# Three shared raw-weight buffers, filled ahead during the attention phases, replace the per-phase weight staging

A Trainium2 kernel in raw Bass, reviewed for correctness before it was run.

## The reference

~~~python
import numpy as np
import jax
import jax.numpy as jnp
def _softmax(x, axis=-1):
    return jax.nn.softmax(x, axis=axis)
def _gelu(x):
    return jax.nn.gelu(x, approximate=True)
def _silu(x):
    return jax.nn.silu(x)
def _sigmoid(x):
    return jax.nn.sigmoid(x)
def _layernorm(x, axis=-1, eps=1e-05):
    m = jnp.mean(x, axis=axis, keepdims=True)
    v = jnp.var(x, axis=axis, keepdims=True)
    return (x - m) / jnp.sqrt(v + eps)
def _scatter_add(tgt, idx, src, axis=0):
    return tgt.at[idx].add(src)
def _segment_sum(src, seg, n):
    return jax.ops.segment_sum(src, seg, n)
kernel_name = 'mk_decoder_postln_d1_seqx_r2_c735e5'
def setup_inputs(seed: int=0):
    np.random.seed(seed)
    _w = jnp.asarray
    def _rec_inputs():
        import jax
        import jax.numpy as jnp
        _rk = jax.random.key(seed)
        x = 7.22e-05 + 1 * jax.random.normal(jax.random.fold_in(_rk, 1), (16, 224, 512), jnp.float32)
        _lenS = 224 - jax.random.randint(jax.random.fold_in(_rk, 7), (16,), 0, max(1, 224 // 4) + 1, jnp.int32)
        _lenS2 = 750 - jax.random.randint(jax.random.fold_in(_rk, 8), (16,), 0, max(1, 750 // 4) + 1, jnp.int32)
        _ctx_1024P = jax.random.normal(jax.random.fold_in(_rk, 11), (16, 16, 512), jnp.float32)
        _ctx_1024c = jax.random.dirichlet(jax.random.fold_in(_rk, 511), 0.3 * jnp.ones((16,), jnp.float32), (16, 750))
        _ctx_1024t = jnp.einsum('bsk,bkd->bsd', _ctx_1024c, _ctx_1024P)
        _ctx_1024t = _ctx_1024t * jax.lax.rsqrt(jnp.mean(jnp.square(_ctx_1024t)) + 1e-12) * 0.953939
        ctx_1024 = 4.13588e-05 + 0.999923 * (_ctx_1024t + 0.3 * jax.random.normal(jax.random.fold_in(_rk, 611), (16, 750, 512), jnp.float32))
        return (x, ctx_1024)
    x, ctx_1024 = _rec_inputs()
    def _L0_attn_setup():
        import jax, jax.numpy as jnp
        import numpy as np
        B, T, EMB, HEADS = (4, 1024, 512, 16)
        CHUNK = EMB // HEADS
        key = jax.random.key(seed)
        kx, kq, kk, kv, ku = jax.random.split(key, 5)
        s = CHUNK ** (-0.5)
        return {'x': jax.random.normal(kx, (B, T, EMB), jnp.float32), 'Wq': jax.random.normal(kq, (CHUNK, CHUNK), jnp.float32) * s, 'Wk': jax.random.normal(kk, (CHUNK, CHUNK), jnp.float32) * s, 'Wv': jax.random.normal(kv, (CHUNK, CHUNK), jnp.float32) * s, 'Wu': jax.random.normal(ku, (EMB, EMB), jnp.float32) * EMB ** (-0.5), 'bu': jnp.zeros((EMB,), jnp.float32)}
    _L0_attn_all = _L0_attn_setup()
    _L0_attn_in = {k: v for k, v in _L0_attn_all.items() if k in ('Wq', 'Wk', 'Wv', 'Wu', 'bu')}
    del _L0_attn_all
    def _L0_xattn_setup():
        import jax, jax.numpy as jnp
        import numpy as np
        B, SQ, SK, D = (4, 1024, 1024, 512)
        key = jax.random.key(seed)
        ks = jax.random.split(key, 8)
        s = 1.0 / np.sqrt(D)
        return {'input_seq': jax.random.normal(ks[0], (B, SQ, D), jnp.float32), 'condition_seq': jax.random.normal(ks[1], (B, SK, D), jnp.float32), 'Wq': jax.random.normal(ks[2], (D, D), jnp.float32) * s, 'bq': jnp.zeros((D,), jnp.float32), 'Wk': jax.random.normal(ks[3], (D, D), jnp.float32) * s, 'bk': jnp.zeros((D,), jnp.float32), 'Wv': jax.random.normal(ks[4], (D, D), jnp.float32) * s, 'bv': jnp.zeros((D,), jnp.float32)}
    _L0_xattn_all = _L0_xattn_setup()
    _L0_xattn_in = {k: v for k, v in _L0_xattn_all.items() if k in ('Wq', 'bq', 'Wk', 'bk', 'Wv', 'bv')}
    del _L0_xattn_all
    def _L0_ffn_setup():
        import jax, jax.numpy as jnp
        import numpy as np
        from jax import lax
        T, B, I, M, O = (128, 64, 512, 512, 512)
        def _xavier(key, shape):
            fan_out, fan_in = shape
            limit = float(np.sqrt(6.0 / (fan_in + fan_out)))
            return jax.random.uniform(key, shape, jnp.float32, -limit, limit)
        key = jax.random.key(seed)
        ks = jax.random.split(key, 9)
        x = jax.random.normal(ks[0], (T, B, I), jnp.float32)
        return {'x': x, 'wf': _xavier(ks[1], (M, I)), 'uf': _xavier(ks[2], (M, M)), 'bf': jnp.zeros((M,), jnp.float32), 'wi': _xavier(ks[3], (M, I)), 'ui': _xavier(ks[4], (M, M)), 'bi': jnp.zeros((M,), jnp.float32), 'wc': _xavier(ks[5], (M, I)), 'uc': _xavier(ks[6], (M, M)), 'bc': jnp.zeros((M,), jnp.float32), 'wo': _xavier(ks[7], (O, I)), 'uo': _xavier(ks[8], (O, M)), 'bo': jnp.zeros((O,), jnp.float32), 'in_c': jnp.zeros((M,), jnp.float32)}
    _L0_ffn_all = _L0_ffn_setup()
    _L0_ffn_in = {k: v for k, v in _L0_ffn_all.items() if k in ('wf', 'uf', 'bf', 'wi', 'ui', 'bi', 'wc', 'uc', 'bc', 'wo', 'uo', 'bo', 'in_c')}
    del _L0_ffn_all
    return {'x': x, 'ctx_1024': ctx_1024, 'L0_attn_Wq': _L0_attn_in['Wq'], 'L0_attn_Wk': _L0_attn_in['Wk'], 'L0_attn_Wv': _L0_attn_in['Wv'], 'L0_attn_Wu': _L0_attn_in['Wu'], 'L0_attn_bu': _L0_attn_in['bu'], 'L0_xattn_Wq': _L0_xattn_in['Wq'], 'L0_xattn_bq': _L0_xattn_in['bq'], 'L0_xattn_Wk': _L0_xattn_in['Wk'], 'L0_xattn_bk': _L0_xattn_in['bk'], 'L0_xattn_Wv': _L0_xattn_in['Wv'], 'L0_xattn_bv': _L0_xattn_in['bv'], 'L0_ffn_wf': _L0_ffn_in['wf'], 'L0_ffn_uf': _L0_ffn_in['uf'], 'L0_ffn_bf': _L0_ffn_in['bf'], 'L0_ffn_wi': _L0_ffn_in['wi'], 'L0_ffn_ui': _L0_ffn_in['ui'], 'L0_ffn_bi': _L0_ffn_in['bi'], 'L0_ffn_wc': _L0_ffn_in['wc'], 'L0_ffn_uc': _L0_ffn_in['uc'], 'L0_ffn_bc': _L0_ffn_in['bc'], 'L0_ffn_wo': _L0_ffn_in['wo'], 'L0_ffn_uo': _L0_ffn_in['uo'], 'L0_ffn_bo': _L0_ffn_in['bo'], 'L0_ffn_in_c': _L0_ffn_in['in_c']}
def reference(x, ctx_1024, L0_attn_Wq, L0_attn_Wk, L0_attn_Wv, L0_attn_Wu, L0_attn_bu, L0_xattn_Wq, L0_xattn_bq, L0_xattn_Wk, L0_xattn_bk, L0_xattn_Wv, L0_xattn_bv, L0_ffn_wf, L0_ffn_uf, L0_ffn_bf, L0_ffn_wi, L0_ffn_ui, L0_ffn_bi, L0_ffn_wc, L0_ffn_uc, L0_ffn_bc, L0_ffn_wo, L0_ffn_uo, L0_ffn_bo, L0_ffn_in_c):
    import jax
    import jax.numpy as jnp
    def _L0_attn_ref(x, Wq, Wk, Wv, Wu, bu):
        import jax, jax.numpy as jnp
        import numpy as np
        B, T, EMB, HEADS = (4, 1024, 512, 16)
        CHUNK = EMB // HEADS
        b, t, d = x.shape
        h = HEADS
        c = d // h
        xh = x.reshape(b, t, h, c)
        scale = d ** (-0.25)
        q = jnp.einsum('bthc,oc->btho', xh, Wq) * scale
        k = jnp.einsum('bthc,oc->btho', xh, Wk) * scale
        v = jnp.einsum('bthc,oc->btho', xh, Wv)
        scores = jnp.einsum('bihc,bjhc->bhij', q, k)
        i = jnp.arange(t)[:, None]
        j = jnp.arange(t)[None, :]
        scores = jnp.where(j > i, -jnp.inf, scores)
        attn = jax.nn.softmax(scores, axis=-1)
        y = jnp.einsum('bhij,bjhc->bihc', attn, v).reshape(b, t, d)
        return y @ Wu.T + bu
    def _L0_xattn_ref(input_seq, condition_seq, Wq, bq, Wk, bk, Wv, bv):
        import jax, jax.numpy as jnp
        import numpy as np
        B, SQ, SK, D = (4, 1024, 1024, 512)
        q = jnp.einsum('bsd,ed->bse', input_seq, Wq) + bq
        k = jnp.einsum('btd,ed->bte', condition_seq, Wk) + bk
        v = jnp.einsum('btd,ed->bte', condition_seq, Wv) + bv
        scores = jnp.einsum('bse,bte->bst', q, k)
        attn = jax.nn.softmax(scores, axis=-1)
        attended = jnp.einsum('bst,bte->bse', attn, v)
        return attended
    def _L0_ffn_ref(x, wf, uf, bf, wi, ui, bi, wc, uc, bc, wo, uo, bo, in_c):
        import jax, jax.numpy as jnp
        import numpy as np
        from jax import lax
        T, B, I, M, O = (128, 64, 512, 512, 512)
        def _xavier(key, shape):
            fan_out, fan_in = shape
            limit = float(np.sqrt(6.0 / (fan_in + fan_out)))
            return jax.random.uniform(key, shape, jnp.float32, -limit, limit)
        batch = x.shape[1]
        c0 = jnp.broadcast_to(in_c, (batch, in_c.shape[0]))
        def step(c, xt):
            ft = jax.nn.sigmoid(xt @ wf.T + c @ uf.T + bf)
            it = jax.nn.sigmoid(xt @ wi.T + c @ ui.T + bi)
            gt = jnp.tanh(xt @ wc.T + c @ uc.T + bc)
            c = ft * c + it * gt
            return (c, None)
        c_final, _ = lax.scan(step, c0, x)
        h = jnp.tanh(jnp.einsum('tbi,oi->tbo', x, wo) + c_final @ uo.T + bo)
        return h
    x = _layernorm(x + _L0_attn_ref(x, L0_attn_Wq, L0_attn_Wk, L0_attn_Wv, L0_attn_Wu, L0_attn_bu), axis=-1)
    x = _layernorm(x + _L0_xattn_ref(x, ctx_1024, L0_xattn_Wq, L0_xattn_bq, L0_xattn_Wk, L0_xattn_bk, L0_xattn_Wv, L0_xattn_bv), axis=-1)
    x = _layernorm(x + _L0_ffn_ref(x, L0_ffn_wf, L0_ffn_uf, L0_ffn_bf, L0_ffn_wi, L0_ffn_ui, L0_ffn_bi, L0_ffn_wc, L0_ffn_uc, L0_ffn_bc, L0_ffn_wo, L0_ffn_uo, L0_ffn_bo, L0_ffn_in_c), axis=-1)
    return x
_drawn_inputs = setup_inputs
def setup_inputs(seed=0):
    import zlib
    import numpy as np
    out = dict(_drawn_inputs(seed))
    spreads = {'L0_attn_bu': (0.0, 0.1),
     'L0_xattn_bq': (0.0, 0.1),
     'L0_xattn_bk': (0.0, 0.8),
     'L0_xattn_bv': (0.0, 0.1),
     'L0_ffn_bf': (0.0, 0.707),
     'L0_ffn_bi': (0.0, 0.691),
     'L0_ffn_bc': (0.0, 0.1),
     'L0_ffn_bo': (0.0, 0.1),
     'L0_ffn_in_c': (0.0, 0.8)}
    factors = {}
    for name, (base, spread) in spreads.items():
        noise = np.random.default_rng([zlib.crc32(name.encode()), seed]).standard_normal(out[name].shape)
        drawn = base * np.exp(spread * noise) if base else spread * noise
        out[name] = jnp.asarray(drawn.astype(out[name].dtype))
    for name, factor in factors.items():
        out[name] = (out[name] * factor).astype(out[name].dtype)
    return out
~~~

## The kernel before

This version passed the check below.

Parts that the change does not touch are left out, as marked.

~~~python
from contextlib import ExitStack
import numpy as np
import concourse.bass as bass
from concourse import mybir
F32 = mybir.dt.float32
F32R = mybir.dt.float32r
BF16 = mybir.dt.bfloat16
ALU = mybir.AluOpType
ACT = mybir.ActivationFunctionType
AX = mybir.AxisListType
B, T, D = 16, 224, 512
H, C = 16, 32
TC = 2
R = T // TC
KC = D // 128
TX = 750
XC, XR = 6, 125
XH = TX // 2
G = 4
NG = H // G
NEG = -1.0e30
EPS = 1e-5
def wait(eng, sem, value):
    if not (isinstance(value, int) and value <= 0):
        eng.wait_ge(sem, value)
def within(n, end):
    return not isinstance(n, int) or 0 <= n < end
def self_attention(nc, io, x1):
    with ExitStack() as ctx:
        def sb(name, shape, dt=F32):
            return ctx.enter_context(nc.sbuf_tensor("a_" + name, shape, dt))
        def sem(name):
            return ctx.enter_context(nc.semaphore("a_" + name))
        identity = sb("identity", [128, 128])
        identity_b = sb("identity_b", [R, R], BF16)
        mask = sb("mask", [R, G, R], BF16)
        wq3 = sb("wq3", [C, 3, C])
# ... lines 38 to 73 left out
        ps_s = ctx.enter_context(nc.psum_tensor("a_ps_s", [128, 3, 512], F32))
        ps_t = ctx.enter_context(nc.psum_tensor("a_ps_t", [128, 3, 512], F32))
        ps_y = ctx.enter_context(nc.psum_tensor("a_ps_y", [128, 2, 512], F32))
# ... lines 77 to 113 left out
        STEPS = B * NG
        block = ctx.enter_context(nc.Block())
        @block.sync
        def _(sp):
            for j in range(3):
                sp.dma_start(wq3[:, j, :], io["wq"]).then_inc(w_in, 16)
                sp.dma_start(wk3[:, j, :], io["wk"]).then_inc(w_in, 16)
            sp.dma_start(wu_raw[:], io["wu_t"].rearrange("(k p) e -> p k e", p=128)).then_inc(w_in, 16)
            sp.wait_ge(const_ready, 1)
            for g in range(G):
                sp.dma_start(wv_diag[C * g:C * g + C, C * g:C * g + C], io["wv"]).then_inc(diag_in, 16)
            sp.dma_start(bu_all[:], io["bu"].rearrange("(a d) -> a d", a=1).to_broadcast((R, D))).then_inc(bu_in, 16)
            def loads(b, g):
# ... lines 127 to 144 left out
                             .rearrange("(c p) d -> p c d", p=R)).then_inc(v_in[g], 16)
            def residual_input(b):
                sp.dma_start(xres[:], io["x"][b].rearrange("(c p) d -> p c d", p=R)).then_inc(res_in, 16)
            def store(b):
                sp.wait_ge(xn_done, TC * (b + 1))
                sp.dma_start(x1[b].rearrange("(c p) d -> p c d", p=R), xn[:]).then_inc(stored, 16)
            for b in range(3):
                for g in range(NG):
                    loads(b, g)
            with sp.Fori(3, B) as b:
                for g in range(NG):
                    loads(b, g)
            values(B - 1, 2)
            values(B - 1, 3)
            sp.wait_ge(r_done, TC * (B - 1))
            residual_input(B - 1)
            for b in range(B - 3, B):
                store(b)
            sp.wait_ge(stored, 16 * B)
        @block.tensor
        def _(pe):
            pe.wait_ge(const_ready, 5)
            pe.wait_ge(w_in, 7 * 16)
            pe.wait_ge(diag_in, 4 * 16)
            pe.matmul(ps_y[0:3 * C, 0, 0:3 * C], wq3[:, :, :], wk3[:, :, :], start=True, stop=True).then_inc(prep_mm, 1)
# ... lines 170 to 269 left out
        def _(act):
            act.wait_ge(prep_mm, 1)
            act.activation(a_f[:], ps_y[0:3 * C, 0, 0:3 * C], ACT.Copy, scale=float(D) ** -0.5).then_inc(prep_act, 1)
            act.wait_ge(prep_act, 1)
            act.activation(a_stack[:], a_f[:], ACT.Copy).then_inc(prep_act, 1)
            for k in range(KC):
                act.wait_ge(prep_mm, 2 + k)
                act.activation(w_hi[:, k, :], ps_s[:, k % 2, :], ACT.Copy).then_inc(prep_act, 1)
            act.wait_ge(const_ready, 5)
            act.activation(identity_r[:], identity[0:R, 0:R], ACT.Copy).then_inc(prep_act, 1)
            act.wait_ge(bu_in, 16)
            act.activation(bu_hi[:], bu_all[:], ACT.Copy).then_inc(prep_act, 1)
            def exp(n, g, banks):
                if not within(n, STEPS):
# ... lines 284 to 293 left out
            def pth(n, g):
# ... lines 295 to 297 left out
                for half in range(2):
                    wait(act, t_done, 3 * n + half + 1)
                    act.activation(pt0_hi[:, g % 2, 2 * half:2 * half + 2, :], ps_t[0:R, half, 0:2 * T], ACT.Copy).then_inc(pth_done, 1)
                wait(act, t_done, 3 * (n + 1))
                act.activation(pt1_hi[:, g % 2, :, :], ps_t[0:R, 2, 0:G * R], ACT.Copy).then_inc(pth_done, 1)
            def yh(n, g, b):
                if not within(n, STEPS):
# ... lines 305 to 312 left out
            def zh(n, g):
# ... lines 314 to 316 left out
                for half in range(2):
                    wait(act, z_done, 2 * n + half + 1)
                    act.activation(zs[:, g % 2, 2 * half:2 * half + 2, :], ps_y[0:3 * C, half, 0:2 * T], ACT.Copy).then_inc(zh_done, 1)
            zh(0, 0)
            zh(1, 1)
# ... lines 322 to 339 left out
        def _(dve):
            dve.wait_ge(prep_act, 2)
            dve.tensor_tensor(a_stack[2 * C:3 * C, :], a_f[2 * C:3 * C, :], a_stack[2 * C:3 * C, :], ALU.subtract).then_inc(prep_dve, 1)
            for k in range(KC):
                dve.wait_ge(prep_act, 3 + k)
                dve.tensor_tensor(w_lo[:, k, :], ps_s[:, k % 2, :], w_hi[:, k, :], ALU.subtract).then_inc(prep_dve, 1)
            dve.wait_ge(prep_act, 4 + KC)
            dve.tensor_tensor(bu_lo[:], bu_all[:], bu_hi[:], ALU.subtract).then_inc(prep_dve, 1)
            def xh(n, g, b):
                if not within(n, STEPS):
# ... lines 350 to 376 left out
            def ptl(n, g, banks):
                if not within(n, STEPS):
                    return
                for bank in banks:
# ... lines 381 to 384 left out
                    else:
                        hi, lo = (pt[:, g % 2, :, :] for pt in (pt1_hi, pt1_lo))
                        src = ps_t[0:R, 2, 0:G * R]
                    dve.tensor_tensor(lo, src, hi, ALU.subtract).then_inc(ptl_done, 1)
            def yl(n, g, half):
                if not within(n, STEPS):
# ... lines 391 to 396 left out
            def zl(n, g):
                if not within(n, STEPS):
                    return
                for half in range(2):
                    wait(dve, zh_done, 2 * n + half + 1)
                    low = zs[2 * C:3 * C, g % 2, 2 * half:2 * half + 2, :]
                    dve.tensor_tensor(low, ps_y[2 * C:3 * C, half, 0:2 * T], low, ALU.subtract).then_inc(zl_done, 1)
            def residual(b):
                if not within(b, B):
# ... lines 406 to 462 left out
        def _(pool):
            pool.memset(wv_diag[:], 0.0).then_inc(const_ready, 1)
            pool.memset(identity[:], 1.0).then_inc(const_ready, 1)
            pool.memset(mask[:], 0.0).then_inc(const_ready, 1)
            pool.memset(mhalf[:], -0.5).then_inc(const_ready, 1)
            pool.wait_ge(const_ready, 4)
            pool.affine_select(out=identity[:], in_=identity[:], compare_op=ALU.is_equal, fill=0.0, base=0,
# ... lines 470 to 472 left out
            pool.wait_ge(prep_id, 2)
            pool.tensor_copy(identity_b[:], identity[0:R, 0:R]).then_inc(const_ready, 1)
            def xl(n, g):
                if not within(n, STEPS):
# ... lines 477 to 480 left out
                low = xs[C:2 * C, g, :, :]
                pool.tensor_tensor(low, xs_raw[C:2 * C, g, :, :], low, ALU.subtract).then_inc(xl_done, 1)
            def vl(n, g):
                if not within(n, STEPS):
# ... lines 485 to 498 left out
            def power(b):
# ... lines 500 to 502 left out
                wait(pool, xn_done, TC * b)
                pool.tensor_tensor(rstd[:], veps[:], mhalf[:], ALU.pow).then_inc(rstd_done, 1)
                wait(pool, rstd_done, b + 1)
            xl(0, 0)
# ... lines 507 to 514 left out
                    xl(n + 3, (g + 3) % NG)
                    vl(n - 2, (g - 2) % NG)
            for b in range(3):
                steps(b)
            with pool.Fori(3, B - 1) as b:
                steps(b)
            steps(B - 1)
            steps(B)
            power(B - 1)
def split_weights(nc, name, plan):
    with ExitStack() as ctx:
        raw = [ctx.enter_context(nc.sbuf_tensor(f"{name}_raw{i}", [128, KC, D], F32)) for i in range(2)]
        landed = [ctx.enter_context(nc.semaphore(f"{name}_landed{i}")) for i in range(2)]
        rounded = ctx.enter_context(nc.semaphore(f"{name}_rounded"))
        split = ctx.enter_context(nc.semaphore(f"{name}_split"))
        block = ctx.enter_context(nc.Block())
        @block.sync
        def _(sp):
            for i, (dram, _, _) in enumerate(plan):
                wait(sp, split, i - 1)
                sp.dma_start(raw[i % 2][:], dram.rearrange("(k p) e -> p k e", p=128)).then_inc(landed[i % 2], 16)
        @block.scalar
        def _(act):
            for i, (_, hi, _) in enumerate(plan):
                act.wait_ge(landed[i % 2], 16 * (i // 2 + 1))
                act.activation(hi[:], raw[i % 2][:], ACT.Copy).then_inc(rounded, 1)
        @block.vector
        def _(dve):
            for i, (_, hi, lo) in enumerate(plan):
                dve.wait_ge(rounded, i + 1)
                dve.tensor_tensor(lo[:], raw[i % 2][:], hi[:], ALU.subtract).then_inc(split, 1)
def cross_attention(nc, io, x1, x2):
    with ExitStack() as ctx:
        def sb(name, shape, dt=F32):
            return ctx.enter_context(nc.sbuf_tensor("x_" + name, shape, dt))
        def sem(name):
            return ctx.enter_context(nc.semaphore("x_" + name))
        identity = sb("identity", [128, 128])
        m_hi = sb("m_hi", [128, KC, D], F32R)
        m_lo = sb("m_lo", [128, KC, D], F32R)
        wv_hi = sb("wv_hi", [128, KC, D], F32R)
        wv_lo = sb("wv_lo", [128, KC, D], F32R)
        zbias = sb("zbias", [128, KC])
        kbias = sb("kbias", [R, D])
        qk_bias = sb("qk_bias", [R, 1])
        bv_all = sb("bv_all", [R, D])
        mhalf = sb("mhalf", [R, TC, 1])
        split_weights(nc, "x_wv", [(io["xwv_t"], wv_hi, wv_lo)])
        weight_products(nc, io, identity, m_hi, m_lo, zbias, kbias, qk_bias, bv_all, mhalf)
        x1_raw = sb("x1_raw", [R, TC, D])
        x1b = sb("x1b", [R, 2, TC, D])
        x1t_hi = sb("x1t_hi", [128, KC, T], F32R)
        x1t_lo = sb("x1t_lo", [128, KC, T], F32R)
        zt_hi = sb("zt_hi", [128, KC, T], F32R)
        zt_lo = sb("zt_lo", [128, KC, T], F32R)
        ct_raw = sb("ct_raw", [128, KC, TX])
        ct_hi = sb("ct_hi", [128, KC, TX + 2], F32R)
        ct_lo = sb("ct_lo", [128, KC, TX + 2], F32R)
# ... lines 573 to 594 left out
        ps_s = ctx.enter_context(nc.psum_tensor("x_ps_s", [128, 4, 512], F32))
        ps_g = ctx.enter_context(nc.psum_tensor("x_ps_g", [128, 2, 512], F32))
        ps_h = ctx.enter_context(nc.psum_tensor("x_ps_h", [128, 2, 512], F32))
# ... lines 598 to 638 left out
        def _(sp):
            def loads(b):
                wait(sp, x1b_done, b)
                wait(sp, x1t_done, b)
                wait(sp, rowbias_done, b)
                sp.dma_start(x1_raw[:], x1[b].rearrange("(c p) d -> p c d", p=R)).then_inc(x1_in, 16)
                wait(sp, ctl_done, KC * b)
                sp.dma_start(ct_raw[:], io["ct"][b].rearrange("(k p) t -> p k t", p=128)).then_inc(ct_in, 16)
                if within(b - 3, B):
                    store(b - 3)
                wait(sp, cxl_done, XC * b)
                sp.dma_start(cx_raw[:], io["cx"][b].rearrange("(c p) d -> p c d", p=XR)).then_inc(cx_in, 16)
            def store(b):
                sp.wait_ge(xn_done, TC * (b + 1))
                sp.dma_start(x2[b].rearrange("(c p) d -> p c d", p=R), xn[:]).then_inc(stored, 16)
            for b in range(3):
                loads(b)
            with sp.Fori(3, B) as b:
                loads(b)
            for b in range(B - 3, B):
                store(b)
            sp.wait_ge(stored, 16 * B)
        @block.tensor
        def _(pe):
            pe.wait_ge(pad_done, 2)
            def x1_turn(b):
                wait(pe, x1_in, 16 * (b + 1))
                wait(pe, otl_done, b - 1)
                for k in range(KC):
                    for c in range(TC):
                        mm = pe.transpose(ps_g[:, k // 2, (k % 2) * T + c * R:(k % 2) * T + c * R + R],
                                          x1_raw[:, c, 128 * k:128 * k + 128], identity[0:R, 0:R])
                mm.then_inc(x1t_done, 1)
            def p_turn(b):
# ... lines 673 to 744 left out
        def _(act):
            def x1th(b):
                wait(act, x1t_done, b + 1)
                wait(act, zt_done, b)
                act.activation(x1t_hi[:, 0:2, :], ps_g[:, 0, 0:2 * T], ACT.Copy)
                act.activation(x1t_hi[:, 2:4, :], ps_g[:, 1, 0:2 * T], ACT.Copy).then_inc(x1th_done, 1)
            def cth(b):
                wait(act, ct_in, 16 * (b + 1))
                wait(act, s_done, TC * b)
                for k in range(KC):
                    act.activation(ct_hi[:, k, 0:TX], ct_raw[:, k, :], ACT.Copy).then_inc(cth_done, 1)
            def pth(b):
                wait(act, pt_done, b + 1)
# ... lines 758 to 767 left out
            def oth(b):
                wait(act, ot_done, b + 1)
                wait(act, out_done, b)
                act.activation(ot_hi[:, 0:2, :], ps_g[:, 0, 0:2 * T], ACT.Copy)
                act.activation(ot_hi[:, 2:4, :], ps_g[:, 1, 0:2 * T], ACT.Copy).then_inc(oth_done, 1)
            def cxh(b):
                wait(act, cx_in, 16 * (b + 1))
                wait(act, ot_done, b)
                for j in range(XC):
                    act.activation(cx_hi[:, j, :], cx_raw[:, j, :], ACT.Copy).then_inc(cxh_done, 1)
            def exp(b):
                wait(act, pt_done, b)
# ... lines 780 to 802 left out
        def _(dve):
            def x1tl(b):
                wait(dve, x1th_done, b + 1)
                dve.tensor_tensor(x1t_lo[:, 0:2, :], ps_g[:, 0, 0:2 * T], x1t_hi[:, 0:2, :], ALU.subtract)
                dve.tensor_tensor(x1t_lo[:, 2:4, :], ps_g[:, 1, 0:2 * T], x1t_hi[:, 2:4, :], ALU.subtract).then_inc(x1tl_done, 1)
            def row_bias(b):
                for c in range(TC):
# ... lines 810 to 813 left out
                wait(dve, shift_done, TC * b)
                dve.tensor_scalar(rowbias[:], rowdot[:], qk_bias[:, 0:1], None, ALU.add).then_inc(rowbias_done, 1)
            def ptl(b):
                wait(dve, pth_done, b + 1)
# ... lines 818 to 827 left out
            def otl(b):
                wait(dve, oth_done, b + 1)
                dve.tensor_tensor(ot_lo[:, 0:2, :], ps_g[:, 0, 0:2 * T], ot_hi[:, 0:2, :], ALU.subtract)
                dve.tensor_tensor(ot_lo[:, 2:4, :], ps_g[:, 1, 0:2 * T], ot_hi[:, 2:4, :], ALU.subtract).then_inc(otl_done, 1)
            def row_max(b):
                wait(dve, rowbias_done, b + 1)
# ... lines 834 to 897 left out
        def _(pool):
# ... lines 899 to 905 left out
            def ctl(b):
                for k in range(KC):
                    wait(pool, cth_done, KC * b + k + 1)
                    pool.tensor_tensor(ct_lo[:, k, 0:TX], ct_raw[:, k, :], ct_hi[:, k, 0:TX], ALU.subtract).then_inc(ctl_done, 1)
            def cxl(b):
                for j in range(XC):
                    wait(pool, cxh_done, XC * b + j + 1)
                    pool.tensor_tensor(cx_lo[:, j, :], cx_raw[:, j, :], cx_hi[:, j, :], ALU.subtract).then_inc(cxl_done, 1)
            def power(b):
                wait(pool, veps_done, b + 1)
                wait(pool, xn_done, TC * b)
                pool.tensor_tensor(rstd[:], veps[:], mhalf[:], ALU.pow).then_inc(rstd_done, 1)
            def step(b, odd):
                if within(b, B):
# ... lines 920 to 923 left out
                if within(b, B):
                    cxl(b)
            for b in range(4):
                step(b, b % 2)
            with pool.Fori(2, B // 2) as i:
                for odd in range(2):
                    step(2 * i + odd, odd)
            for b in range(B, B + 2):
                step(b, b % 2)
def weight_products(nc, io, identity, m_hi, m_lo, zbias, kbias, qk_bias, bv_all, mhalf):
    with ExitStack() as ctx:
        wq = ctx.enter_context(nc.sbuf_tensor("xp_wq", [128, KC, D], F32))
        wk = ctx.enter_context(nc.sbuf_tensor("xp_wk", [128, KC, D], F32))
        bq = ctx.enter_context(nc.sbuf_tensor("xp_bq", [128, KC, 1], F32))
        bk = ctx.enter_context(nc.sbuf_tensor("xp_bk", [128, KC, 1], F32))
        bk_all = ctx.enter_context(nc.sbuf_tensor("xp_bk_all", [128, KC, R], F32))
        ones = ctx.enter_context(nc.sbuf_tensor("xp_ones", [128, R], F32))
        ps = ctx.enter_context(nc.psum_tensor("xp_ps", [128, 8, 512], F32))
        w_in = ctx.enter_context(nc.semaphore("xp_w_in"))
        made = ctx.enter_context(nc.semaphore("xp_made"))
        spread = ctx.enter_context(nc.semaphore("xp_spread"))
        mm_done = ctx.enter_context(nc.semaphore("xp_mm_done"))
        hi_done = ctx.enter_context(nc.semaphore("xp_hi_done"))
        lo_done = ctx.enter_context(nc.semaphore("xp_lo_done"))
        block = ctx.enter_context(nc.Block())
        @block.sync
        def _(sp):
            sp.dma_start(wq[:], io["xwq"].rearrange("(k p) e -> p k e", p=128)).then_inc(w_in, 16)
            sp.dma_start(wk[:], io["xwk"].rearrange("(k p) e -> p k e", p=128)).then_inc(w_in, 16)
            sp.dma_start(bv_all[:], io["xbv"].rearrange("(a d) -> a d", a=1).to_broadcast((R, D))).then_inc(w_in, 16)
            with nc.allow_non_contiguous_dma(reason="biases by partition"):
                sp.dma_start(bq[:], io["xbq"].rearrange("(k p a) -> p k a", p=128, a=1)).then_inc(w_in, 16)
                sp.dma_start(bk[:], io["xbk"].rearrange("(k p a) -> p k a", p=128, a=1)).then_inc(w_in, 16)
            sp.wait_ge(w_in, 80)
        @block.gpsimd
        def _(pool):
            pool.memset(identity[:], 1.0).then_inc(made, 1)
            pool.memset(mhalf[:], -0.5).then_inc(made, 1)
            pool.memset(ones[:], 1.0).then_inc(made, 1)
            pool.wait_ge(made, 3)
            pool.affine_select(out=identity[:], in_=identity[:], compare_op=ALU.is_equal, fill=0.0, base=0,
                               pattern=[[-1, 128]], channel_multiplier=1).then_inc(made, 1)
        @block.vector
        def _(dve):
            dve.wait_ge(made, 3)
            dve.wait_ge(w_in, 80)
            for k in range(KC):
                dve.tensor_scalar(bk_all[:, k, :], ones[:], bk[:, k, :], None, ALU.mult).then_inc(spread, 1)
            for dk in range(KC):
                dve.wait_ge(hi_done, dk + 1)
                dve.tensor_tensor(m_lo[:, dk, :], ps[:, dk, :], m_hi[:, dk, :], ALU.subtract).then_inc(lo_done, 1)
            dve.wait_ge(mm_done, KC + 1)
            dve.tensor_copy(zbias[:], ps[:, 4, 0:KC])
            dve.tensor_copy(kbias[:], ps[0:R, 5, :])
            dve.tensor_copy(qk_bias[:], ps[0:R, 6, 0:1]).then_inc(lo_done, 1)
        @block.scalar
        def _(act):
            for dk in range(KC):
                act.wait_ge(mm_done, dk + 1)
                act.activation(m_hi[:, dk, :], ps[:, dk, :], ACT.Copy).then_inc(hi_done, 1)
        @block.tensor
        def _(pe):
            pe.wait_ge(w_in, 80)
            for dk in range(KC):
                for k in range(KC):
                    mm = pe.matmul(ps[:, dk, :], wq[:, k, 128 * dk:128 * dk + 128], wk[:, k, :], start=(k == 0), stop=(k == KC - 1))
                mm.then_inc(mm_done, 1)
            pe.wait_ge(spread, KC)
            for ck in range(KC):
                for k in range(KC):
                    pe.matmul(ps[:, 4, ck:ck + 1], wk[:, k, 128 * ck:128 * ck + 128], bq[:, k, :], start=(k == 0), stop=(k == KC - 1))
            for k in range(KC):
                pe.matmul(ps[0:R, 5, :], bk_all[:, k, :], wq[:, k, :], start=(k == 0), stop=(k == KC - 1))
            for k in range(KC):
                mm = pe.matmul(ps[0:R, 6, 0:1], bk_all[:, k, :], bq[:, k, :], start=(k == 0), stop=(k == KC - 1))
            mm.then_inc(mm_done, 1)
def feed_forward(nc, io, x2, out):
    with ExitStack() as ctx:
        c_hi = ctx.enter_context(nc.sbuf_tensor("f_c_hi", [128, KC, T], F32R))
        c_lo = ctx.enter_context(nc.sbuf_tensor("f_c_lo", [128, KC, T], F32R))
        identity = ctx.enter_context(nc.sbuf_tensor("f_identity", [128, 128], F32))
        wo, uo = (tuple(ctx.enter_context(nc.sbuf_tensor(f"f_{n}_{part}", [128, KC, D], F32R)) for part in ("hi", "lo"))
                  for n in ("wo", "uo"))
        recurrence(nc, io, x2, identity, c_hi, c_lo, wo, uo)
        output_gate(nc, io, x2, out, identity, c_hi, c_lo, wo, uo)
def recurrence(nc, io, x2, identity, c_hi, c_lo, wo, uo):
    GATES = ("f", "i", "c")
    HC = KC // 2
    with ExitStack() as ctx:
        def sb(name, shape, dt=F32):
            return ctx.enter_context(nc.sbuf_tensor("f_" + name, shape, dt))
        def sem(name):
            return ctx.enter_context(nc.semaphore("f_" + name))
        w = {n: (sb(n + "_hi", [128, KC, D], F32R), sb(n + "_lo", [128, KC, D], F32R))
             for n in ("wf", "wi", "wc", "uf", "ui", "uc")}
        w_raw = [sb(f"w_raw{i}", [128, KC, D]) for i in range(3)]
        plan = [(io[n + "_t"], *w[n]) for n in w] + [(io["uo_t"], *uo), (io["wo_t"], *wo)]
        bias = sb("bias", [128, 3, KC])
        bias_raw = sb("bias_raw", [128, 3, KC])
        c0 = sb("c0", [128, KC])
        x2_raw = sb("x2_raw", [R, TC, D])
        xt_hi = sb("xt_hi", [128, KC, T], F32R)
        xt_lo = sb("xt_lo", [128, KC, T], F32R)
        gate = sb("gate", [128, 3, KC, T])
        keep = sb("keep", [128, KC, T])
        fresh = sb("fresh", [128, KC, T])
        c = sb("c", [128, KC, T])
        ps_gate = ctx.enter_context(nc.psum_tensor("f_ps_gate", [128, 6, 512], F32))
        ps_x = ctx.enter_context(nc.psum_tensor("f_ps_x", [128, 2, 512], F32))
        made = sem("made")
        w_in = [sem(f"w_in{i}") for i in range(3)]
        w_rounded = sem("w_rounded")
        w_split = sem("w_split")
        b_in = sem("b_in")
        bias_done = sem("bias_done")
        x2_in = sem("x2_in")
        xt_done = sem("xt_done")
        xth_done = sem("xth_done")
        xtl_done = sem("xtl_done")
        xpart_done = sem("xpart_done")
# ... lines 1044 to 1051 left out
        cl_done = sem("cl_done")
        block = ctx.enter_context(nc.Block())
        def region(bank, k):
            return ps_gate[:, bank, k * T:k * T + T]
        @block.sync
        def _(sp):
            def load(b):
                wait(sp, xt_done, b)
                sp.dma_start(x2_raw[:], x2[b].rearrange("(c p) d -> p c d", p=R)).then_inc(x2_in, 16)
            load(0)
            for i in range(3):
                sp.dma_start(w_raw[i][:], plan[i][0].rearrange("(k p) e -> p k e", p=128)).then_inc(w_in[i], 16)
            with nc.allow_non_contiguous_dma(reason="biases by partition"):
                for j, n in enumerate(GATES):
                    sp.dma_start(bias_raw[:, j, :], io["b" + n].rearrange("(k p) -> p k", p=128)).then_inc(b_in, 16)
                sp.dma_start(c0[:], io["in_c"].rearrange("(k p) -> p k", p=128)).then_inc(b_in, 16)
            for i in range(3, len(plan)):
                sp.wait_ge(w_split, i - 2)
                sp.dma_start(w_raw[i % 3][:], plan[i][0].rearrange("(k p) e -> p k e", p=128)).then_inc(w_in[i % 3], 16)
            with sp.Fori(1, B) as b:
                load(b)
        @block.gpsimd
        def _(pool):
            pool.memset(identity[:], 1.0).then_inc(made, 1)
            pool.memset(keep[:], 0.0).then_inc(made, 1)
            pool.wait_ge(made, 2)
            pool.affine_select(out=identity[:], in_=identity[:], compare_op=ALU.is_equal, fill=0.0, base=0,
                               pattern=[[-1, 128]], channel_multiplier=1).then_inc(made, 1)
            for i in range(6, 8):
                _, hi, lo = plan[i]
                pool.wait_ge(w_in[i % 3], 16 * (i // 3 + 1))
                pool.wait_ge(w_split, i)
                pool.tensor_copy(hi[:], w_raw[i % 3][:]).then_inc(w_rounded, 1)
                pool.wait_ge(w_rounded, i + 1)
                pool.tensor_tensor(lo[:], w_raw[i % 3][:], hi[:], ALU.subtract).then_inc(w_split, 1)
        @block.tensor
        def _(pe):
            pe.wait_ge(made, 3)
            def x_turn(b):
                wait(pe, x2_in, 16 * (b + 1))
                wait(pe, xtl_done, b)
                for k in range(KC):
                    for q in range(TC):
                        mm = pe.transpose(ps_x[:, k // 2, (k % 2) * T + q * R:(k % 2) * T + q * R + R],
                                          x2_raw[:, q, 128 * k:128 * k + 128], identity[0:R, 0:R])
                mm.then_inc(xt_done, 1)
            def x_part(b):
                wait(pe, xtl_done, b + 1)
                for half in range(2):
                    for j, n in enumerate(GATES):
                        bank = 3 * half + j
                        if isinstance(b, int) and b == 0 and half == 0:
                            pe.wait_ge(w_split, j + 1)
                        wait(pe, act_done, 6 * (b - 1) + bank + 1)
                        for k2 in range(HC):
# ... lines 1107 to 1114 left out
            def c_part(b):
                wait(pe, cl_done, 2 * (b + 1))
                for half in range(2):
                    for j, n in enumerate(GATES):
                        bank = 3 * half + j
                        if isinstance(b, int) and b == 0 and half == 0:
                            pe.wait_ge(w_split, 3 + j + 1)
                        for k2 in range(HC):
                            i = 0
# ... lines 1124 to 1141 left out
        def _(act):
            act.wait_ge(b_in, 64)
            act.activation(bias[:, 0:2, :], bias_raw[:, 0:2, :], ACT.Copy, scale=0.5).then_inc(bias_done, 1)
            act.activation(bias[:, 2, :], bias_raw[:, 2, :], ACT.Copy).then_inc(bias_done, 1)
            act.wait_ge(bias_done, 2)
            def xth(b):
                wait(act, xt_done, b + 1)
                wait(act, xpart_done, b)
                act.activation(xt_hi[:, 0:2, :], ps_x[:, 0, 0:2 * T], ACT.Copy)
                act.activation(xt_hi[:, 2:4, :], ps_x[:, 1, 0:2 * T], ACT.Copy).then_inc(xth_done, 1)
            def gates(b):
                for half in range(2):
# ... lines 1154 to 1158 left out
                            a = act.activation(gate[:, j, m, :], region(3 * half + j, k2), ACT.Tanh, bias=bias[:, j, m:m + 1],
                                               scale=0.5 if j < 2 else 1.0)
                        a.then_inc(act_done, 1)
            def step(b, more=True):
                if more:
                    xth(b + 1)
                gates(b)
            xth(0)
            for i in range(6):
                act.wait_ge(w_in[i % 3], 16 * (i // 3 + 1))
                act.activation(plan[i][1][:], w_raw[i % 3][:], ACT.Copy).then_inc(w_rounded, 1)
            step(0)
            with act.Fori(1, B - 1) as b:
                step(b)
            step(B - 1, more=False)
        @block.vector
        def _(dve):
            def start():
                dve.wait_ge(b_in, 64)
                dve.wait_ge(made, 2)
                for k in range(KC):
                    dve.tensor_scalar(c[:, k, :], keep[:, k, :], c0[:, k:k + 1], None, ALU.add).then_inc(c_start, 1)
                dve.wait_ge(c_start, KC)
                dve.tensor_copy(c_hi[:], c[:]).then_inc(c_start, 1)
                dve.wait_ge(c_start, KC + 1)
                dve.tensor_tensor(c_lo[:], c[:], c_hi[:], ALU.subtract).then_inc(cl_done, 2)
            def xtl(b):
                wait(dve, xth_done, b + 1)
                dve.tensor_tensor(xt_lo[:, 0:2, :], ps_x[:, 0, 0:2 * T], xt_hi[:, 0:2, :], ALU.subtract)
                dve.tensor_tensor(xt_lo[:, 2:4, :], ps_x[:, 1, 0:2 * T], xt_hi[:, 2:4, :], ALU.subtract).then_inc(xtl_done, 1)
            def state(b):
                for half in range(2):
# ... lines 1191 to 1203 left out
                for half in range(2):
# ... lines 1205 to 1207 left out
                    wait(dve, gate_done, 6 * (b + 1))
                    dve.tensor_copy(c_hi[:, cols, :], c[:, cols, :]).then_inc(ch_done, 1)
                    wait(dve, ch_done, n + 1)
                    dve.tensor_tensor(c_lo[:, cols, :], c[:, cols, :], c_hi[:, cols, :], ALU.subtract).then_inc(cl_done, 1)
            def step(b, more=True):
                if more:
                    xtl(b + 1)
                state(b)
            xtl(0)
            for i in range(6):
                dve.wait_ge(w_rounded, i + 1)
                dve.tensor_tensor(plan[i][2][:], w_raw[i % 3][:], plan[i][1][:], ALU.subtract).then_inc(w_split, 1)
                if i == 1:
                    start()
            step(0)
            with dve.Fori(1, B - 1) as b:
                step(b)
            step(B - 1, more=False)
def output_gate(nc, io, x2, out, identity, c_hi, c_lo, wo, uo):
    SLOTS = 4
    with ExitStack() as ctx:
        def sb(name, shape, dt=F32):
            return ctx.enter_context(nc.sbuf_tensor("o_" + name, shape, dt))
        def sem(name):
            return ctx.enter_context(nc.semaphore("o_" + name))
        bo_all = sb("bo_all", [R, D])
        mhalf = sb("mhalf", [R, TC, 1])
        base = sb("base", [R, TC, D])
        x2_raw = sb("x2_raw", [R, SLOTS, TC, D])
# ... lines 1237 to 1246 left out
        ps_x = ctx.enter_context(nc.psum_tensor("o_ps_x", [128, 2, 2, 512], F32))
        ps_o = ctx.enter_context(nc.psum_tensor("o_ps_o", [128, 2, 2, 512], F32))
# ... lines 1249 to 1268 left out
        def _(sp):
            sp.dma_start(bo_all[:], io["bo"].rearrange("(a d) -> a d", a=1).to_broadcast((R, D))).then_inc(bo_in, 16)
            def load(n, u):
                wait(sp, r_done, n - SLOTS + 1)
                sp.dma_start(x2_raw[:, u, :, :], x2[n].rearrange("(c p) d -> p c d", p=R)).then_inc(x2_in[u], 16)
            def store(n, s):
                sp.wait_ge(y_done, n + 1)
# ... lines 1276 to 1416 left out
        def _(pool):
            pool.memset(mhalf[:], -0.5).then_inc(made, 1)
            pool.wait_ge(made, 1)
            def residual(n, u):
# ... lines 1421 to 1423 left out
            def power(n, u):
                wait(pool, veps_done, n + 1)
                wait(pool, y_done, n - 1)
                pool.tensor_tensor(rstd[:, u % 2, :, :], veps[:, u % 2, :, :], mhalf[:], ALU.pow).then_inc(rstd_done, 1)
            def steps(i):
                for u in range(SLOTS):
                    residual(SLOTS * i + u, u)
                    power(SLOTS * i + u, u)
            steps(0)
            with pool.Fori(1, B // SLOTS) as i:
                steps(i)
def decoder(nc, io, out):
    x1 = nc.dram_tensor("x1_scratch", (B, T, D), F32, kind="Internal").ap()
    x2 = nc.dram_tensor("x2_scratch", (B, T, D), F32, kind="Internal").ap()
    self_attention(nc, io, x1)
    cross_attention(nc, io, x1, x2)
    feed_forward(nc, io, x2, out)
def kernel(**inputs):
    from concourse import bacc
    from concourse.bass_utils import run_bass_kernel_spmd
    a = {k: np.asarray(v) for k, v in inputs.items()}
    laid_out = {
        "x": a["x"],
        "xt": a["x"].reshape(B, T, H, C).transpose(0, 3, 2, 1),
        "cx": a["ctx_1024"],
        "ct": a["ctx_1024"].transpose(0, 2, 1),
        "wq": a["L0_attn_Wq"],
        "wk": a["L0_attn_Wk"],
        "wv": a["L0_attn_Wv"],
        "wu_t": a["L0_attn_Wu"].T,
        "bu": a["L0_attn_bu"],
        "xwq": a["L0_xattn_Wq"],
        "xwk": a["L0_xattn_Wk"],
        "xwv_t": a["L0_xattn_Wv"].T,
# ... lines 1458 to 1468 left out
    for name, array in laid_out.items():
        arrays["in_" + name] = np.ascontiguousarray(array)
        io[name] = nc.dram_tensor("in_" + name, array.shape, F32, kind="ExternalInput").ap()
    out = nc.dram_tensor("out", (B, T, D), F32, kind="ExternalOutput").ap()
# ... lines 1473 to 1476 left out
~~~

## The change

The change hides the weight loads at the start of cross-attention and of the recurrence behind the phase that runs before each of them. `decoder` now owns three raw weight buffers and three DMA semaphores for the whole kernel. Self-attention's sync engine fetches `xwq`, `xwk` and `xwv_t` into them, and cross-attention's sync engine then fetches `wf_t`, `wi_t` and `wc_t`. The separate `split_weights` block disappears, and its hi/lo split of Wv is interleaved with the M product inside `weight_products`.

~~~diff
--- before.py
+++ after.py
@@ -24,9 +24,11 @@
     if not (isinstance(value, int) and value <= 0):
         eng.wait_ge(sem, value)
 def within(n, end):
     return not isinstance(n, int) or 0 <= n < end
-def self_attention(nc, io, x1):
+def load_weight(sp, buffer, landed, dram):
+    sp.dma_start(buffer[:], dram.rearrange("(k p) e -> p k e", p=128)).then_inc(landed, 16)
+def self_attention(nc, io, x1, raw, raw_in):
     with ExitStack() as ctx:
         def sb(name, shape, dt=F32):
             return ctx.enter_context(nc.sbuf_tensor("a_" + name, shape, dt))
         def sem(name):
@@ -150,8 +152,10 @@
                 sp.dma_start(x1[b].rearrange("(c p) d -> p c d", p=R), xn[:]).then_inc(stored, 16)
             for b in range(3):
                 for g in range(NG):
                     loads(b, g)
+            for i, name in enumerate(("xwq", "xwk", "xwv_t")):
+                load_weight(sp, raw[i], raw_in[i], io[name])
             with sp.Fori(3, B) as b:
                 for g in range(NG):
                     loads(b, g)
             values(B - 1, 2)
@@ -520,31 +524,9 @@
                 steps(b)
             steps(B - 1)
             steps(B)
             power(B - 1)
-def split_weights(nc, name, plan):
-    with ExitStack() as ctx:
-        raw = [ctx.enter_context(nc.sbuf_tensor(f"{name}_raw{i}", [128, KC, D], F32)) for i in range(2)]
-        landed = [ctx.enter_context(nc.semaphore(f"{name}_landed{i}")) for i in range(2)]
-        rounded = ctx.enter_context(nc.semaphore(f"{name}_rounded"))
-        split = ctx.enter_context(nc.semaphore(f"{name}_split"))
-        block = ctx.enter_context(nc.Block())
-        @block.sync
-        def _(sp):
-            for i, (dram, _, _) in enumerate(plan):
-                wait(sp, split, i - 1)
-                sp.dma_start(raw[i % 2][:], dram.rearrange("(k p) e -> p k e", p=128)).then_inc(landed[i % 2], 16)
-        @block.scalar
-        def _(act):
-            for i, (_, hi, _) in enumerate(plan):
-                act.wait_ge(landed[i % 2], 16 * (i // 2 + 1))
-                act.activation(hi[:], raw[i % 2][:], ACT.Copy).then_inc(rounded, 1)
-        @block.vector
-        def _(dve):
-            for i, (_, hi, lo) in enumerate(plan):
-                dve.wait_ge(rounded, i + 1)
-                dve.tensor_tensor(lo[:], raw[i % 2][:], hi[:], ALU.subtract).then_inc(split, 1)
-def cross_attention(nc, io, x1, x2):
+def cross_attention(nc, io, x1, x2, raw, raw_in):
     with ExitStack() as ctx:
         def sb(name, shape, dt=F32):
             return ctx.enter_context(nc.sbuf_tensor("x_" + name, shape, dt))
         def sem(name):
@@ -558,10 +540,9 @@
         kbias = sb("kbias", [R, D])
         qk_bias = sb("qk_bias", [R, 1])
         bv_all = sb("bv_all", [R, D])
         mhalf = sb("mhalf", [R, TC, 1])
-        split_weights(nc, "x_wv", [(io["xwv_t"], wv_hi, wv_lo)])
-        weight_products(nc, io, identity, m_hi, m_lo, zbias, kbias, qk_bias, bv_all, mhalf)
+        weight_products(nc, io, raw, raw_in, identity, m_hi, m_lo, wv_hi, wv_lo, zbias, kbias, qk_bias, bv_all, mhalf)
         x1_raw = sb("x1_raw", [R, TC, D])
         x1b = sb("x1b", [R, 2, TC, D])
         x1t_hi = sb("x1t_hi", [128, KC, T], F32R)
         x1t_lo = sb("x1t_lo", [128, KC, T], F32R)
@@ -652,8 +633,10 @@
                 sp.wait_ge(xn_done, TC * (b + 1))
                 sp.dma_start(x2[b].rearrange("(c p) d -> p c d", p=R), xn[:]).then_inc(stored, 16)
             for b in range(3):
                 loads(b)
+            for i, name in enumerate(("wf_t", "wi_t", "wc_t")):
+                load_weight(sp, raw[i], raw_in[i], io[name])
             with sp.Fori(3, B) as b:
                 loads(b)
             for b in range(B - 3, B):
                 store(b)
@@ -929,12 +912,11 @@
                 for odd in range(2):
                     step(2 * i + odd, odd)
             for b in range(B, B + 2):
                 step(b, b % 2)
-def weight_products(nc, io, identity, m_hi, m_lo, zbias, kbias, qk_bias, bv_all, mhalf):
+def weight_products(nc, io, raw, raw_in, identity, m_hi, m_lo, wv_hi, wv_lo, zbias, kbias, qk_bias, bv_all, mhalf):
+    wq, wk, wv = raw
     with ExitStack() as ctx:
-        wq = ctx.enter_context(nc.sbuf_tensor("xp_wq", [128, KC, D], F32))
-        wk = ctx.enter_context(nc.sbuf_tensor("xp_wk", [128, KC, D], F32))
         bq = ctx.enter_context(nc.sbuf_tensor("xp_bq", [128, KC, 1], F32))
         bk = ctx.enter_context(nc.sbuf_tensor("xp_bk", [128, KC, 1], F32))
         bk_all = ctx.enter_context(nc.sbuf_tensor("xp_bk_all", [128, KC, R], F32))
         ones = ctx.enter_context(nc.sbuf_tensor("xp_ones", [128, R], F32))
@@ -947,15 +929,13 @@
         lo_done = ctx.enter_context(nc.semaphore("xp_lo_done"))
         block = ctx.enter_context(nc.Block())
         @block.sync
         def _(sp):
-            sp.dma_start(wq[:], io["xwq"].rearrange("(k p) e -> p k e", p=128)).then_inc(w_in, 16)
-            sp.dma_start(wk[:], io["xwk"].rearrange("(k p) e -> p k e", p=128)).then_inc(w_in, 16)
             sp.dma_start(bv_all[:], io["xbv"].rearrange("(a d) -> a d", a=1).to_broadcast((R, D))).then_inc(w_in, 16)
             with nc.allow_non_contiguous_dma(reason="biases by partition"):
                 sp.dma_start(bq[:], io["xbq"].rearrange("(k p a) -> p k a", p=128, a=1)).then_inc(w_in, 16)
                 sp.dma_start(bk[:], io["xbk"].rearrange("(k p a) -> p k a", p=128, a=1)).then_inc(w_in, 16)
-            sp.wait_ge(w_in, 80)
+            sp.wait_ge(w_in, 48)
         @block.gpsimd
         def _(pool):
             pool.memset(identity[:], 1.0).then_inc(made, 1)
             pool.memset(mhalf[:], -0.5).then_inc(made, 1)
@@ -965,30 +945,36 @@
                                pattern=[[-1, 128]], channel_multiplier=1).then_inc(made, 1)
         @block.vector
         def _(dve):
             dve.wait_ge(made, 3)
-            dve.wait_ge(w_in, 80)
+            dve.wait_ge(w_in, 48)
             for k in range(KC):
                 dve.tensor_scalar(bk_all[:, k, :], ones[:], bk[:, k, :], None, ALU.mult).then_inc(spread, 1)
             for dk in range(KC):
-                dve.wait_ge(hi_done, dk + 1)
+                dve.wait_ge(hi_done, 2 * dk + 1)
+                dve.tensor_tensor(wv_lo[:, dk, :], wv[:, dk, :], wv_hi[:, dk, :], ALU.subtract).then_inc(lo_done, 1)
+                dve.wait_ge(hi_done, 2 * dk + 2)
                 dve.tensor_tensor(m_lo[:, dk, :], ps[:, dk, :], m_hi[:, dk, :], ALU.subtract).then_inc(lo_done, 1)
             dve.wait_ge(mm_done, KC + 1)
             dve.tensor_copy(zbias[:], ps[:, 4, 0:KC])
             dve.tensor_copy(kbias[:], ps[0:R, 5, :])
             dve.tensor_copy(qk_bias[:], ps[0:R, 6, 0:1]).then_inc(lo_done, 1)
         @block.scalar
         def _(act):
+            act.wait_ge(raw_in[2], 16)
             for dk in range(KC):
+                act.activation(wv_hi[:, dk, :], wv[:, dk, :], ACT.Copy).then_inc(hi_done, 1)
                 act.wait_ge(mm_done, dk + 1)
                 act.activation(m_hi[:, dk, :], ps[:, dk, :], ACT.Copy).then_inc(hi_done, 1)
         @block.tensor
         def _(pe):
-            pe.wait_ge(w_in, 80)
+            pe.wait_ge(raw_in[0], 16)
+            pe.wait_ge(raw_in[1], 16)
             for dk in range(KC):
                 for k in range(KC):
                     mm = pe.matmul(ps[:, dk, :], wq[:, k, 128 * dk:128 * dk + 128], wk[:, k, :], start=(k == 0), stop=(k == KC - 1))
                 mm.then_inc(mm_done, 1)
+            pe.wait_ge(w_in, 48)
             pe.wait_ge(spread, KC)
             for ck in range(KC):
                 for k in range(KC):
                     pe.matmul(ps[:, 4, ck:ck + 1], wk[:, k, 128 * ck:128 * ck + 128], bq[:, k, :], start=(k == 0), stop=(k == KC - 1))
@@ -996,18 +982,18 @@
                 pe.matmul(ps[0:R, 5, :], bk_all[:, k, :], wq[:, k, :], start=(k == 0), stop=(k == KC - 1))
             for k in range(KC):
                 mm = pe.matmul(ps[0:R, 6, 0:1], bk_all[:, k, :], bq[:, k, :], start=(k == 0), stop=(k == KC - 1))
             mm.then_inc(mm_done, 1)
-def feed_forward(nc, io, x2, out):
+def feed_forward(nc, io, x2, out, raw, raw_in):
     with ExitStack() as ctx:
         c_hi = ctx.enter_context(nc.sbuf_tensor("f_c_hi", [128, KC, T], F32R))
         c_lo = ctx.enter_context(nc.sbuf_tensor("f_c_lo", [128, KC, T], F32R))
         identity = ctx.enter_context(nc.sbuf_tensor("f_identity", [128, 128], F32))
         wo, uo = (tuple(ctx.enter_context(nc.sbuf_tensor(f"f_{n}_{part}", [128, KC, D], F32R)) for part in ("hi", "lo"))
                   for n in ("wo", "uo"))
-        recurrence(nc, io, x2, identity, c_hi, c_lo, wo, uo)
+        recurrence(nc, io, x2, identity, c_hi, c_lo, wo, uo, raw, raw_in)
         output_gate(nc, io, x2, out, identity, c_hi, c_lo, wo, uo)
-def recurrence(nc, io, x2, identity, c_hi, c_lo, wo, uo):
+def recurrence(nc, io, x2, identity, c_hi, c_lo, wo, uo, raw, raw_in):
     GATES = ("f", "i", "c")
     HC = KC // 2
     with ExitStack() as ctx:
         def sb(name, shape, dt=F32):
@@ -1015,9 +1001,8 @@
         def sem(name):
             return ctx.enter_context(nc.semaphore("f_" + name))
         w = {n: (sb(n + "_hi", [128, KC, D], F32R), sb(n + "_lo", [128, KC, D], F32R))
              for n in ("wf", "wi", "wc", "uf", "ui", "uc")}
-        w_raw = [sb(f"w_raw{i}", [128, KC, D]) for i in range(3)]
         plan = [(io[n + "_t"], *w[n]) for n in w] + [(io["uo_t"], *uo), (io["wo_t"], *wo)]
         bias = sb("bias", [128, 3, KC])
         bias_raw = sb("bias_raw", [128, 3, KC])
         c0 = sb("c0", [128, KC])
@@ -1030,9 +1015,8 @@
         c = sb("c", [128, KC, T])
         ps_gate = ctx.enter_context(nc.psum_tensor("f_ps_gate", [128, 6, 512], F32))
         ps_x = ctx.enter_context(nc.psum_tensor("f_ps_x", [128, 2, 512], F32))
         made = sem("made")
-        w_in = [sem(f"w_in{i}") for i in range(3)]
         w_rounded = sem("w_rounded")
         w_split = sem("w_split")
         b_in = sem("b_in")
         bias_done = sem("bias_done")
@@ -1058,17 +1042,15 @@
             def load(b):
                 wait(sp, xt_done, b)
                 sp.dma_start(x2_raw[:], x2[b].rearrange("(c p) d -> p c d", p=R)).then_inc(x2_in, 16)
             load(0)
-            for i in range(3):
-                sp.dma_start(w_raw[i][:], plan[i][0].rearrange("(k p) e -> p k e", p=128)).then_inc(w_in[i], 16)
             with nc.allow_non_contiguous_dma(reason="biases by partition"):
                 for j, n in enumerate(GATES):
                     sp.dma_start(bias_raw[:, j, :], io["b" + n].rearrange("(k p) -> p k", p=128)).then_inc(b_in, 16)
                 sp.dma_start(c0[:], io["in_c"].rearrange("(k p) -> p k", p=128)).then_inc(b_in, 16)
             for i in range(3, len(plan)):
                 sp.wait_ge(w_split, i - 2)
-                sp.dma_start(w_raw[i % 3][:], plan[i][0].rearrange("(k p) e -> p k e", p=128)).then_inc(w_in[i % 3], 16)
+                load_weight(sp, raw[i % 3], raw_in[i % 3], plan[i][0])
             with sp.Fori(1, B) as b:
                 load(b)
         @block.gpsimd
         def _(pool):
@@ -1078,13 +1060,13 @@
             pool.affine_select(out=identity[:], in_=identity[:], compare_op=ALU.is_equal, fill=0.0, base=0,
                                pattern=[[-1, 128]], channel_multiplier=1).then_inc(made, 1)
             for i in range(6, 8):
                 _, hi, lo = plan[i]
-                pool.wait_ge(w_in[i % 3], 16 * (i // 3 + 1))
+                pool.wait_ge(raw_in[i % 3], 16 * (i // 3 + 2))
                 pool.wait_ge(w_split, i)
-                pool.tensor_copy(hi[:], w_raw[i % 3][:]).then_inc(w_rounded, 1)
+                pool.tensor_copy(hi[:], raw[i % 3][:]).then_inc(w_rounded, 1)
                 pool.wait_ge(w_rounded, i + 1)
-                pool.tensor_tensor(lo[:], w_raw[i % 3][:], hi[:], ALU.subtract).then_inc(w_split, 1)
+                pool.tensor_tensor(lo[:], raw[i % 3][:], hi[:], ALU.subtract).then_inc(w_split, 1)
         @block.tensor
         def _(pe):
             pe.wait_ge(made, 3)
             def x_turn(b):
@@ -1164,10 +1146,10 @@
                     xth(b + 1)
                 gates(b)
             xth(0)
             for i in range(6):
-                act.wait_ge(w_in[i % 3], 16 * (i // 3 + 1))
-                act.activation(plan[i][1][:], w_raw[i % 3][:], ACT.Copy).then_inc(w_rounded, 1)
+                act.wait_ge(raw_in[i % 3], 16 * (i // 3 + 2))
+                act.activation(plan[i][1][:], raw[i % 3][:], ACT.Copy).then_inc(w_rounded, 1)
             step(0)
             with act.Fori(1, B - 1) as b:
                 step(b)
             step(B - 1, more=False)
@@ -1215,9 +1197,9 @@
                 state(b)
             xtl(0)
             for i in range(6):
                 dve.wait_ge(w_rounded, i + 1)
-                dve.tensor_tensor(plan[i][2][:], w_raw[i % 3][:], plan[i][1][:], ALU.subtract).then_inc(w_split, 1)
+                dve.tensor_tensor(plan[i][2][:], raw[i % 3][:], plan[i][1][:], ALU.subtract).then_inc(w_split, 1)
                 if i == 1:
                     start()
             step(0)
             with dve.Fori(1, B - 1) as b:
@@ -1434,11 +1416,14 @@
                 steps(i)
 def decoder(nc, io, out):
     x1 = nc.dram_tensor("x1_scratch", (B, T, D), F32, kind="Internal").ap()
     x2 = nc.dram_tensor("x2_scratch", (B, T, D), F32, kind="Internal").ap()
-    self_attention(nc, io, x1)
-    cross_attention(nc, io, x1, x2)
-    feed_forward(nc, io, x2, out)
+    with ExitStack() as ctx:
+        raw = [ctx.enter_context(nc.sbuf_tensor(f"w_raw{i}", [128, KC, D], F32)) for i in range(3)]
+        raw_in = [ctx.enter_context(nc.semaphore(f"w_raw_in{i}")) for i in range(3)]
+        self_attention(nc, io, x1, raw, raw_in)
+        cross_attention(nc, io, x1, x2, raw, raw_in)
+        feed_forward(nc, io, x2, out, raw, raw_in)
 def kernel(**inputs):
     from concourse import bacc
     from concourse.bass_utils import run_bass_kernel_spmd
     a = {k: np.asarray(v) for k, v in inputs.items()}
~~~

## The check

The check is the build for the chip, then a run in the instruction-level simulator with its race detector on. The run must end, and the outputs must be finite and agree with the reference within bounds. The ways it can end:

A. it passes
B. a data race: two accesses to the same memory (SBUF, PSUM or DRAM) that nothing orders, a PSUM bank conflict among them
C. a semaphore race: a wait that different increments can meet, or an increment or clear that is not ordered with a wait and can change what the wait sees
D. deadlock or hang: instructions wait on each other for ever, whether the build finds the cycle, the simulator stops, or the run times out
E. NaN or inf turns up in an output or on the way
F. wrong values: finite, but they differ from the reference by more than the check allows
G. a read of memory that was never written or still holds another tile's data, or an access out of bounds
H. the build refuses the kernel: no space, an operand or instruction that the hardware rules do not allow, or a check of the builder such as low-precision accumulation
I. the chip stops the program with an error

## The review, before the run

**Raw buffer lifetimes.** No engine in self-attention waits on `raw_in`. This is harmless, because `raw` and `raw_in` are opened in `decoder` and outlive every phase, so neither the bytes nor the semaphores can be handed to anyone else.

- First fill: nothing touched the buffers earlier.
- Readers in `weight_products`: PE waits on `raw_in[0]` and `raw_in[1]` at 16, and ACT on `raw_in[2]` at 16. DVE reads `wv` only after `hi_done`, which ACT raises after its own wait, so the order is transitive.
- Second fill: SP issues it in cross-attention's main block, after the block holding all those reads has ended. The old code relied on the same boundary. `split_weights` ended with a DVE read of its raw tile that no one waited for, and later blocks read `wv_lo` and `m_lo` with no semaphore of their own.
- No engine in the main cross-attention block reads `raw`. It uses `m_*` and `wv_*`.

**Counts on `raw_in`.** Each semaphore stands at 16 after self-attention and 32 after cross-attention.

- Recurrence loads i=3..7 give 48, 64 on [0], 48, 64 on [1] and 48 on [2].
- The waits `16 * (i // 3 + 2)` ask for 32 at i=0..2, 48 at i=3..5 and 64 at i=6,7. All match.
- A refill for i waits on `w_split >= i - 2`. That means DVE has split plan[i-3], after ACT waited for that buffer's previous load.
- So two loads are never in flight on one semaphore, and no buffer is overwritten under a reader. Pool's reads for i=6,7 come last, with no later load.

**Contents.** The prefetch order `wf_t, wi_t, wc_t` equals plan[0..2]. `wq, wk, wv = raw` matches `xwq, xwk, xwv_t`. The rearrangement is the same `(k p) e -> p k e`.

**`weight_products` counts.**

- `w_in` now has three DMAs, which is 48, and every wait says 48.
- ACT alternates a wv chunk and an M chunk, so `hi_done` is 2dk+1 and then 2dk+2. DVE waits for exactly those values in that order.
- PE's M product needs only wq and wk. It waits on `w_in` and `spread` before it touches `bq` or `bk_all`.

**Deadlock.** DVE raises `spread` before its first `hi_done` wait. PE finishes all M groups before it waits on `spread`. ACT needs only `raw_in[2]` and `mm_done`. There is no cycle. The added SP loads in the attention phases contain no wait.

**PSUM.** Bank dk goes PE, then ACT on `mm_done`, then DVE on `hi_done >= 2 * dk + 2`. PE is then in another bank. The accumulation groups are unchanged.

**Space, the least trusted place.** The buffers add 3 × 8 KiB to phases that did not carry them.

- The recurrence does not grow, since it already held three such tiles. It totals about 196,200 bytes per partition.
- Cross-attention's visible tiles come to about 100,000 bytes. The omitted cx tiles (36.9 KB), probabilities (6 KB), pt (10.8 KB), ot (7.2 KB), residual, xn and scratch bring it to about 171 KB.
- With 24.6 KB more it is about 196 KB. The Trainium skill's SBUF page gives roughly 208 KiB (213 KB) usable on trn2. This fits, although the hidden declarations make it an estimate.
- Self-attention and the output gate look well below that.

**Names and operands.** The tensor names `w_raw{i}` and semaphores `w_raw_in{i}` do not collide with the prefixed ones. Visible uses of `w_raw` and the recurrence's `w_in` are all replaced. The matmul operands stay F32 as before.

**Numerics.** The same Copy rounding and subtraction are done, now chunk by chunk. All 4 chunks of wv_hi and wv_lo are written before the main block.

Chances: A 90, B 2, C 2, D 1, E 0.5, F 1, G 0.5, H 2.5, I 0.5.
Forecast: A

## The result

The version passed the check.

## Which parts matter

Each of these was run through the same check:

- the change without its part at lines 957 to 982 (from `sp.wait_ge(w_in, 80)`) of the kernel before: deadlocked ("DeadlockException: Deadlock detected! / simulate(): machine quiescent with 51 timeline(s) still parked — deadlock: /   core 0 I-3249: parked on SemWait { wait: SyncWait { sync_type: semaphore, id: 146, ant_name: Some("xp_w_in"), wait_mode: sem_ge_imm, wait_value: Some(80), wait_reg: None }, receive_overhead_ns: 7 }")

## Why

**Reuse of the raw buffers between phases.** `raw` and `raw_in` are opened in `decoder`, so no phase frees them while a load is in flight. The delicate reuse is the second fill, `load_weight(sp, raw[i], raw_in[i], io[name])` with `wf_t`, `wi_t`, `wc_t`. It overwrites wq, wk and wv, which `weight_products` reads. Those reads lie in an earlier Block.

SP also passes waits raised by the same engines afterwards. Before the fill it has run `loads(1)`, which requires:

- `x1t_done >= 1`, raised by PE after its weight matmuls in program order;
- `rowbias_done >= 1`, raised by DVE after its wv subtractions;
- `ctl_done >= KC`, raised by Pool after ACT's `cth_done`, and ACT's wv copies precede that in ACT's order.

Issuing the fill before the first trips would have dropped that second line of protection and left only the Block boundary (not run).

**Counts on `raw_in`.** Each semaphore receives 16 from self-attention and 32 in total by cross-attention.

- In the recurrence, [0] goes to 48 and 64 (i=3, 6), [1] to 48 and 64 (i=4, 7), and [2] to 48 (i=5).
- The waits `16 * (i // 3 + 2)` ask for 32, 48 and 64 at i=0..2, 3..5 and 6..7. Each is the exact total after its own load.
- Keeping the old `+ 1` would let ACT pass i=3 at 32, a value reached before uf is fetched, so it could round the raw wf again (not run).

**One load in flight per semaphore.** The refill for i follows `sp.wait_ge(w_split, i - 2)`, so plan[i-3] has been split, and ACT had waited for that buffer's previous load. The Trainium skill's DMA page warns that two transfers sharing one semaphore can meet a wait early; here that cannot arise.

**`w_in` in `weight_products`.** Removing the wq and wk DMAs leaves three, which is 48. This count is decided by a run. Without the part from line 957 to 982, the three DMAs remain three, but SP and DVE still wait for 80. The tool reports a wait on `xp_w_in` with value 80.

In code order, DVE's wait for 80 stands before the `tensor_scalar` that raises `spread`. On the PE side, `pe.wait_ge(spread, KC)` stands after the M groups. So DVE waits for increments that nobody issues, and PE then waits for DVE. It is a count that is never reached, not a cycle. The message does not say which engine owned the quoted instruction.

**The interleaved `hi_done`.** ACT alone raises it, as wv chunk then M chunk for each dk. DVE waits for `2 * dk + 1` before the wv subtraction and `2 * dk + 2` before reading `ps[:, dk, :]`. With the old `dk + 1` before `m_lo`, the first wait would be met by the wv chunk, ahead of `m_hi` (not run).

**No cycle.** PE's M groups need only `raw_in[0]` and `raw_in[1]`. ACT needs `raw_in[2]` and `mm_done`. DVE finishes `spread` before it waits on `hi_done`.

**Contents and numerics.** `("xwq", "xwk", "xwv_t")` matches `wq, wk, wv = raw`, and `("wf_t", "wi_t", "wc_t")` matches plan[0..2]. The hi/lo operations are the same, now by chunk.

**Space.** The pass shows that the three raw buffers, 24 KiB per partition, fit in every phase; the recurrence already held three of that size. It does not show the margin.

**Not settled.** The only run with a part left out tests the `w_in` count; the part left out also holds the interleaved wv split and its `hi_done` waits. It parks before anything could be learnt about the wv split, the prefetch order or the second fill. No timing is shown, so whether the loads are really hidden is open.

## On a chip

The pass does not show that the prefetches overlap the attention phases on a chip, or what they cost the other loads. The Trainium skill's DMA page says that SP's transfers share the same 16 DMA engines with all others, and no timing is shown. On correctness, nothing shown points to a difference on the chip for the changed code.

## The review in hindsight

The forecast was right. The deciding step was counting each `raw_in` semaphore across all three phases, 16, 32, 48, 64, against `16 * (i // 3 + 2)`, together with "`w_in` now has three DMAs, which is 48, and every wait says 48." The run without the part at lines 957 to 982 confirms how much that second count carries.

One argument was thinner than the code allows. For the second fill the review rested on the block boundary and on the old code's reliance on it. `loads(1)` comes before that fill and already waits on `x1t_done`, `rowbias_done` and `ctl_done`, which tie SP to PE and DVE directly and to ACT through Pool. The space figure was an estimate over omitted declarations; the pass shows only that the kernel fits.

## What to carry to other kernels

When a DMA moves out of a block, recount every wait on the semaphore it used to raise, on every engine: here a left-over 80 against three DMAs parked the machine. When a buffer and its semaphore are made to outlive one phase, write down the running total after each fill and check each wait against it, because an old per-phase threshold may already be met. Where a semaphore's waits ask for less than the total of all transfers issued on it, check that no later transfer is issued on it before those that a wait counts have landed, since completions of a later transfer can satisfy a wait meant for an earlier one.
